# A change to a kernel

A Trainium2 kernel in Tile for eight cores. Each change is traced through the code before it is run; then its result is given, and at the end why.

## The inputs

From the reference program:

~~~python
kernel_name = 'mk_flamingo_gated_d1_seqx_r4_59b707'
~~~

The reference program's inputs, by name, type and shape, before any split over the cores:

~~~text
x: bfloat16 [4, 512, 256]
ctx_1024: bfloat16 [4, 512, 256]
g_xattn: bfloat16 [1]
g_ffn: bfloat16 [1]
L0_xattn_wq: bfloat16 [256, 256]
L0_xattn_bq: bfloat16 [256]
L0_xattn_wk: bfloat16 [256, 256]
L0_xattn_bk: bfloat16 [256]
L0_xattn_wv: bfloat16 [256, 256]
L0_xattn_bv: bfloat16 [256]
L0_ffn_Wq: bfloat16 [256, 256]
L0_ffn_Wk_c: bfloat16 [256, 64]
L0_ffn_Wv_c: bfloat16 [256, 64]
L0_ffn_Wk: bfloat16 [64, 256]
L0_ffn_Wv: bfloat16 [64, 256]
L0_ffn_Wo: bfloat16 [256, 256]
L0_ffn_W_shared_in: bfloat16 [256, 1024]
L0_ffn_W_shared_out: bfloat16 [512, 256]
L0_ffn_W1_shared: bfloat16 [256, 1024]
L0_ffn_W2_experts: bfloat16 [8, 512, 256]
L0_ffn_Wg_gate: bfloat16 [256, 2]
L0_ffn_We_gate: bfloat16 [256, 8]
L0_ffn_group_bias: bfloat16 [2]
L0_ffn_expert_bias: bfloat16 [8]
L0_ffn_norm1_w: bfloat16 [256]
L0_ffn_norm2_w: bfloat16 [256]
~~~

## The kernel

This version passes the check below.

~~~python
import numpy as np
import ml_dtypes
import concourse.bass as bass
import concourse.tile as tile
from concourse.masks import make_identity
from concourse import mybir
from concourse.libnrt import (
    PhysicalAddress,
    get_dma_mask_from_physical,
    logical_to_physical_core_id,
)
from concourse.kernels.custom_comms.operand import DstId, remote_transfer
F32 = mybir.dt.float32
F16 = mybir.dt.float16
BF = mybir.dt.bfloat16
AF = mybir.ActivationFunctionType
OP = mybir.AluOpType
AX = mybir.AxisListType
BATCH = ("core_a", "core_b")
def input_shard_spec():
    return {
        "x": (BATCH, "hbm", None),
        "ctx_1024": (BATCH, None, None),
    }
def _tables():
    ident = np.eye(128)
    mask = np.zeros((128, 8, 128), np.float32)
    for h in range(8):
        mask[h * 16:(h + 1) * 16, h, :] = 1
    p = np.arange(128) % 16
    inv = 1.0 / 10000.0 ** (np.arange(0, 16, 2, dtype=np.float32) / 16)
    ang = np.arange(512, dtype=np.float32)[None, :] * inv[p // 2][:, None].astype(np.float32)
    rope = np.stack([np.cos(ang), np.sin(ang)], 1).reshape(128, 2, 2, 256)
    rope = np.ascontiguousarray(rope.transpose(2, 0, 1, 3)).astype(np.float32)
    return ident, mask, rope
def _engines(mask, n, skip=0):
    es = [e for e in range(16) if mask >> e & 1 and not skip >> e & 1][:n]
    assert len(es) == n
    return sum(1 << e for e in es)
SHIFT2 = 24.0
SUM_MAX = 1e25
class Kern:
    def __init__(self, tc, ins, outs):
        self.tc, self.nc, self.ins, self.outs = tc, tc.nc, ins, outs
    def load(self):
        nc, ins, cp = self.nc, self.ins, self.cp
        _, mask, rope = _tables()
        t = lambda shape, dt, name: cp.tile(shape, dt, name=name)
        I = lambda k: ins["L0_xattn_" + k]
        Fn = lambda k: ins["L0_ffn_" + k]
        bc = lambda ap, n: ap[:].rearrange("(o n) -> o n", o=1).broadcast_to([128, n])
        rows = lambda ap: ap[:, :].rearrange("(c p) o -> p c o", p=128)
        self.x_bf = t([128, 2, 256], BF, "x_bf")
        nc.sync.dma_start(out=self.x_bf[:], in_=ins["x"][0].rearrange("(c p) d -> p c d", p=128))
        self.wnat = {k: t([128, 2, 256], BF, "n" + k) for k in ("wk", "wq", "wv")}
        nc.scalar.dma_start(out=self.wnat["wk"][:], in_=rows(I("wk")))
        self.ctx = t([128, 4, 256], BF, "ctx")
        nc.sync.dma_start(out=self.ctx[:], in_=ins["ctx_1024"][0].rearrange("(c p) d -> p c d", p=128))
        self.bias = t([128, 3, 256], BF, "bias")
        nc.sync.dma_start(out=self.wnat["wq"][:], in_=rows(I("wq")))
        nc.sync.dma_start(out=self.bias[:, 1, :], in_=bc(I("bk"), 256))
        nc.sync.dma_start(out=self.bias[:, 0, :], in_=bc(I("bq"), 256))
        self.mask = t([128, 8, 128], F16, "mask")
        nc.sync.dma_start(out=self.mask[:], in_=nc.inline_tensor(mask.astype(np.float16), name="hmask")[:])
        nc.sync.dma_start(out=self.wnat["wv"][:], in_=rows(I("wv")))
        nc.sync.dma_start(out=self.bias[:, 2, :], in_=bc(I("bv"), 256))
        self.warm = t([128, 1], F32, "warm")
        nc.vector.memset(self.warm[:], 0.0)
        nc.scalar.activation(self.warm[:], self.warm[:], AF.Exp)
        self.ident = t([128, 128], BF, "ident")
        make_identity(nc, self.ident[:])
        self.identh = t([128, 128], F16, "identh")
        nc.gpsimd.tensor_copy(self.identh[:], self.ident[:])
        self.eps = t([128, 1], F32, "eps")
        nc.vector.memset(self.eps[:], 1e-6)
        self.mhalf = t([128, 2], F32, "mhalf")
        nc.gpsimd.memset(self.mhalf[:], -0.5)
        self.avg = t([128, 1], BF, "avg")
        nc.vector.memset(self.avg[:], 1.0 / 128)
        self.idle = t([128, 512], BF, "idle")
        nc.vector.memset(self.idle[:], 0.0)
        self.keep_warm(6)
        self.one = t([128, 1], BF, "one")
        nc.vector.memset(self.one[:], 1.0)
        self.g = t([128, 2], BF, "g")
        self.tg = t([128, 2], F32, "tg")
    def load_late(self):
        nc, ins, cp = self.nc, self.ins, self.cp
        rope = _tables()[2]
        t = lambda shape, dt, name: cp.tile(shape, dt, name=name)
        Fn = lambda k: ins["L0_ffn_" + k]
        bc = lambda ap, n: ap[:].rearrange("(o n) -> o n", o=1).broadcast_to([128, n])
        rows = lambda ap: ap[:, :].rearrange("(c p) o -> p c o", p=128)
        self.Wc = t([128, 2, 128], BF, "Wc")
        nc.sync.dma_start(out=self.Wc[:, :, 0:64], in_=rows(Fn("Wk_c")))
        nc.sync.dma_start(out=self.Wc[:, :, 64:128], in_=rows(Fn("Wv_c")))
        self.Wkv = t([128, 256], BF, "Wkv")
        nc.sync.dma_start(out=self.Wkv[0:64, :], in_=Fn("Wk")[:, :])
        nc.sync.dma_start(out=self.Wkv[64:128, :], in_=Fn("Wv")[:, :])
        self.Wq = t([128, 2, 256], BF, "Wq")
        nc.sync.dma_start(out=self.Wq[:], in_=rows(Fn("Wq")))
        self.rope = t([128, 2, 256], F32, "rope")
        half = nc.sync.partition_id() % 2
        rt = nc.inline_tensor(rope, name="ropetab")
        nc.sync.dma_start(out=self.rope[:], in_=rt[bass.ds(half, 1)].rearrange("o p a t -> (o p) a t"))
        self.Wo = t([128, 2, 256], BF, "Wo")
        nc.sync.dma_start(out=self.Wo[:], in_=rows(Fn("Wo")))
        nc.gpsimd.dma_start(out=self.g[:, 0:1], in_=bc(ins["g_xattn"], 1))
        nc.gpsimd.dma_start(out=self.g[:, 1:2], in_=bc(ins["g_ffn"], 1))
        self.n1 = t([128, 256], BF, "n1")
        nc.gpsimd.dma_start(out=self.n1[:], in_=bc(Fn("norm1_w"), 256))
        self.n2 = t([128, 256], BF, "n2")
        nc.gpsimd.dma_start(out=self.n2[:], in_=bc(Fn("norm2_w"), 256))
        self.Wg = t([128, 2, 10], BF, "Wg")
        nc.gpsimd.dma_start(out=self.Wg[:, :, 0:2], in_=rows(Fn("Wg_gate")))
        nc.gpsimd.dma_start(out=self.Wg[:, :, 2:10], in_=rows(Fn("We_gate")))
        self.gb = t([128, 10], BF, "gb")
        nc.gpsimd.dma_start(out=self.gb[:, 0:2], in_=bc(Fn("group_bias"), 2))
        nc.gpsimd.dma_start(out=self.gb[:, 2:10], in_=bc(Fn("expert_bias"), 8))
        self.W1 = t([128, 2, 1024], BF, "W1")
        nc.sync.dma_start(out=self.W1[:], in_=rows(Fn("W1_shared")))
        self.Ws = t([128, 2, 1024], BF, "Ws")
        nc.sync.dma_start(out=self.Ws[:], in_=rows(Fn("W_shared_in")))
        self.Wso = t([128, 4, 256], BF, "Wso")
        nc.sync.dma_start(out=self.Wso[:], in_=rows(Fn("W_shared_out")))
        self.W2 = t([128, 8, 4, 256], BF, "W2")
        for j in range(4):
            nc.sync.dma_start(
                out=self.W2[:, 2 * j:2 * j + 2], in_=Fn("W2_experts")[2 * j:2 * j + 2].rearrange("e (c p) d -> p e c d", p=128))
    def evac(self, eng, dst, src, scale=1.0):
        nc = self.nc
        if eng == "act":
            nc.scalar.activation(dst, src, AF.Copy, scale=scale)
        elif scale == 1.0:
            nc.vector.tensor_copy(dst, src)
        else:
            nc.vector.tensor_scalar(dst, src, scale, None, op0=OP.mult)
    def wtile(self, shape, dt, name):
        return self.wp.tile(shape, dt, name=name, tag="w")
    def stile(self, shape, dt, name):
        return self.scp.tile(shape, dt, name=name, tag="s")
    def ftile(self, shape, dt, name):
        return self.fp.tile(shape, dt, name=name, tag="f")
    def otile(self, shape, dt, name):
        return self.op.tile(shape, dt, name=name, tag="o")
    def transpose2(self, dst, src, eng, ps=None):
        nc = self.nc
        if ps is None:
            ps = self.wtile([128, 2, 128], F16, "tps")
        for c in range(2):
            nc.tensor.transpose(ps[:, c, :], src[:, c * 128:(c + 1) * 128], self.identh[:])
        self.evac(eng, dst, ps[:])
    def qblocks(self, dst, qT, grp):
        src = qT.rearrange("p (o t) -> p o t", o=1).broadcast_to([128, 8, 128])
        self.nc.vector.tensor_tensor(dst[:, grp], src, self.mask[:], op=OP.mult)
    def keep_warm(self, n):
        ps = self.wtile([128, 512], F32, "warm_ps")
        for _ in range(n):
            self.nc.tensor.matmul(ps[:], lhsT=self.idle[:, 0:128], rhs=self.idle[:], start=True, stop=True)
    def S(self, i):
        nc = self.nc
        qblk, grp, kt, _, _, _, shift = self.steps[i]
        s = self.stile([128, 8, 128], F32, "s_ps")
        for a in range(2):
            nc.tensor.matmul(s[:, 4 * a:4 * a + 4, :], lhsT=kt(), rhs=qblk()[:, grp, 4 * a:4 * a + 4, :], start=True, stop=True)
        p = self.pp.tile([128, 8, 128], BF, name="p_sb")
        self.exp = nc.scalar.activation(p[:], s[:], AF.Exp, bias=-shift).ins
        self.probs[i] = p
    def P(self, i):
        nc = self.nc
        _, grp, _, v, o_ps, first, _ = self.steps[i]
        p = self.probs.pop(i)
        for h in range(8):
            nc.tensor.matmul(o_ps()[:, grp * 8 + h, :], lhsT=p[:, h, :], rhs=v()[:, grp * 8 + h, :],
                             start=first and h == 0, stop=True, skip_group_check=True)
    def normalized(self, o, o_ps, grp, slot):
        nc = self.nc
        rc = self.rcs[:, slot, grp * 8:grp * 8 + 8].rearrange("p (h o) -> p h o", o=1)
        nc.vector.reciprocal(rc, o_ps[:, grp * 8:grp * 8 + 8, 16:17])
        nc.vector.tensor_tensor(o.rearrange("p (h e) -> p h e", h=8), o_ps[:, grp * 8:grp * 8 + 8, 0:16],
                                rc.broadcast_to([128, 8, 16]), op=OP.mult)
    def start(self):
        tc, nc = self.tc, self.nc
        t = lambda shape, dt, name: self.cp.tile(shape, dt, name=name)
        self.rcs = t([128, 4, 16], F32, "rcs")
        st = t([128, 2, 6], F32, "bst")
        mv = t([128, 2, 2], F32, "bmv")
        rs = t([128, 2], F32, "brs")
        for qt in range(2):
            nc.vector.bn_stats(st[:, qt, :], self.x_bf[:, qt, :])
        for qt in range(2):
            nc.vector.bn_aggr(mv[:, qt, :], st[:, qt, :])
        nc.vector.tensor_scalar(rs[:], mv[:, :, 1], 1e-5, None, op0=OP.add)
        self.pow0 = nc.gpsimd.tensor_tensor(rs[:], rs[:], self.mhalf[:], op=OP.pow).ins
        wT = {}
        wT["wk"] = self.wtrans("wk", self.wtile, "act")
        ctxT = t([128, 2, 512], BF, "ctxT")
        cps = []
        for ic in range(2):
            cps.append(self.stile([128, 512], BF, "cps"))
            for c in range(4):
                nc.tensor.transpose(cps[ic][:, c * 128:(c + 1) * 128], self.ctx[:, c, ic * 128:(ic + 1) * 128], self.ident[:])
        self.evac("act", ctxT[:, 0, :], cps[0][:])
        wT["wq"] = self.wtrans("wq", self.wtile, "act")
        xn = t([128, 2, 256], F16, "xn")
        xnT = t([128, 2, 256], F16, "xnT")
        xps = self.otile([128, 2, 2, 128], F16, "xps")
        for qt in range(2):
            nc.vector.tensor_scalar(xn[:, qt, :], self.x_bf[:, qt, :], mv[:, qt, 0:1], rs[:, qt:qt + 1],
                                    op0=OP.subtract, op1=OP.mult)
            for c in range(2):
                nc.tensor.transpose(xps[:, c, qt, :], xn[:, qt, c * 128:(c + 1) * 128], self.identh[:])
        nc.vector.tensor_copy(ctxT[:, 1, :], cps[1][:])
        nc.vector.tensor_copy(xnT[:], xps[:].rearrange("p c q t -> p c (q t)"))
        bps = self.otile([128, 4], F32, "bps")
        bcol = t([128, 4], F32, "bcol")
        for j in range(4):
            nc.tensor.matmul(bps[:, j:j + 1], lhsT=self.bias[:, j // 2, (j % 2) * 128:(j % 2 + 1) * 128], rhs=self.avg[:],
                             start=True, stop=True, skip_group_check=True)
        nc.vector.tensor_copy(bcol[:], bps[:])
        kT = [t([128, 512], F16, "kT%d" % g) for g in range(2)]
        qT = [t([128, 256], F16, "qT%d" % g) for g in range(2)]
        self.qblk = [[t([128, 2, 8, 128], F16, "qblk%d%d" % (a, i)) for i in range(2)] for a in range(2)]
        self.kT1 = kT
        self.v1 = [t([128, 16, 17], BF, "v%d" % c) for c in range(4)]
        for c in range(4):
            nc.gpsimd.memset(self.v1[c][:, :, 16:17], 1.0)
        for qt in range(2):
            nc.gpsimd.memset(self.vv[qt][0][:, :, 16:17], 1.0)
        def kq(grp):
            gs = slice(grp * 128, (grp + 1) * 128)
            ps = self.wtile([128, 512], F32, "pk")
            for ic in range(2):
                nc.tensor.matmul(ps[:], lhsT=wT["wk"][:, ic, gs], rhs=ctxT[:, ic, :], start=(ic == 0), stop=(ic == 1))
            nc.scalar.activation(kT[grp][:], ps[:], AF.Identity, bias=bcol[:, 2 + grp:3 + grp])
            ps = self.wtile([128, 256], F32, "pq")
            for ic in range(2):
                nc.tensor.matmul(ps[:], lhsT=wT["wq"][:, ic, gs], rhs=xnT[:, ic, :], start=(ic == 0), stop=(ic == 1))
            nc.vector.tensor_scalar(qT[grp][:], ps[:], bcol[:, grp:grp + 1], 0.25, op0=OP.add, op1=OP.mult)
            self.qblocks(self.qblk[0][0], qT[grp][:, 0:128], grp)
        def values(c):
            ps = self.wtile([128, 256], F32, "pv")
            for ic in range(2):
                nc.tensor.matmul(ps[:], lhsT=ctxT[:, ic, c * 128:(c + 1) * 128], rhs=wT["wv"][:, ic, :],
                                 start=(ic == 0), stop=(ic == 1))
            nc.vector.tensor_tensor(self.v1[c][:, :, 0:16], ps[:].rearrange("p (h e) -> p h e", h=16),
                                    self.bias[:, 2, :].rearrange("p (h e) -> p h e", h=16), op=OP.add)
        kq(0)
        kq(1)
        wT["wv"] = self.wtrans("wv", self.otile, "act")
        self.S(0)
        self.S(1)
        values(0)
        values(1)
        values(2)
        self.S(2)
        self.P(0)
        values(3)
        self.S(3)
        self.P(1)
        for grp in range(2):
            self.qblocks(self.qblk[0][1], qT[grp][:, 128:256], grp)
    def wtrans(self, k, pool, eng):
        nc = self.nc
        ps = pool([128, 2, 256], BF, "wps")
        for oc in range(2):
            for ic in range(2):
                nc.tensor.transpose(ps[:, ic, oc * 128:(oc + 1) * 128],
                                    self.wnat[k][:, oc, ic * 128:(ic + 1) * 128], self.ident[:])
        w = self.cp.tile([128, 2, 256], BF, name="T" + k)
        self.evac(eng, w[:], ps[:])
        return w
    def compose(self):
        nc = self.nc
        with self.tc.issue_after(self.exp):
            nc.scalar.activation(self.tg[:], self.g[:], AF.Tanh)
        t = lambda shape, dt, name: self.cp.tile(shape, dt, name=name)
        pair = lambda ap: ap.rearrange("p (a two) -> p a two", two=2)
        ps = self.wtile([128, 2, 128], BF, "pwc")
        for ic in range(2):
            nc.tensor.transpose(ps[:, ic, :], self.Wc[:, ic, :], self.ident[:])
        WcT = t([128, 2, 128], BF, "WcT")
        nc.vector.tensor_copy(WcT[:], ps[:])
        yield
        self.Wkr = t([128, 2, 2, 256], F16, "Wkr")
        self.Wvf = t([128, 2, 256], F16, "Wvf")
        for ic in range(2):
            ps = self.wtile([128, 256], F32, "pwk")
            nc.tensor.matmul(ps[:], lhsT=WcT[0:64, ic, :], rhs=self.Wkv[0:64, :], start=True, stop=True)
            nc.vector.tensor_copy(self.Wkr[:, ic, 0, :], ps[:])
            d, s = pair(self.Wkr[:, ic, 1, :]), pair(self.Wkr[:, ic, 0, :])
            nc.gpsimd.tensor_scalar(d[:, :, 0], s[:, :, 1], -1.0, None, op0=OP.mult)
            nc.gpsimd.tensor_copy(d[:, :, 1], s[:, :, 0])
            ps = self.wtile([128, 256], F32, "pwv")
            nc.tensor.matmul(ps[:], lhsT=WcT[64:128, ic, :], rhs=self.Wkv[64:128, :], start=True, stop=True)
            nc.vector.tensor_copy(self.Wvf[:, ic, :], ps[:])
            yield
        self.Wqr = t([128, 2, 2, 256], BF, "Wqr")
        with self.tc.issue_after(self.pow0):
            for ic in range(2):
                nc.gpsimd.tensor_scalar(self.Wqr[:, ic, 0, :], self.Wq[:, ic, :], 0.25, None, op0=OP.mult)
                d, s = pair(self.Wqr[:, ic, 1, :]), pair(self.Wqr[:, ic, 0, :])
                nc.gpsimd.tensor_scalar(d[:, :, 0], s[:, :, 1], -1.0, None, op0=OP.mult)
                nc.gpsimd.tensor_copy(d[:, :, 1], s[:, :, 0])
            self.n2g = t([128, 256], F32, "n2g")
            nc.gpsimd.tensor_scalar(self.n2g[:], self.n2[:], self.tg[:, 1:2], None, op0=OP.mult)
    def middle(self, qt, exchange=True):
        nc, sp = self.nc, self.sp
        ev = "act" if qt else "dve"
        x1 = self.x1[qt]
        st = sp.tile([128, 2, 6], F32, name="cst")
        o = sp.tile([128, 256], F32, name="o_sb")
        for grp in range(2):
            gs = slice(grp * 128, (grp + 1) * 128)
            self.normalized(o[:, gs], self.o1[qt], grp, qt)
            nc.vector.scalar_tensor_tensor(x1[:, gs], o[:, gs], self.tg[:, 0:1], self.x_bf[:, qt, gs], op0=OP.mult, op1=OP.add)
            nc.vector.bn_stats(st[:, grp, :], x1[:, gs])
            if grp == 0:
                yield
        mv = sp.tile([128, 2], F32, name="cmv")
        nc.vector.bn_aggr(mv[:], st[:])
        rs = sp.tile([128, 1], F32, name="crs")
        nc.vector.tensor_scalar(rs[:], mv[:, 1:2], 1e-5, None, op0=OP.add)
        nc.gpsimd.tensor_tensor(rs[:], rs[:], self.mhalf[:, 0:1], op=OP.pow)
        srch = sp.tile([128, 256], F16, name="srch")
        nc.vector.tensor_scalar(srch[:], x1[:], mv[:, 0:1], rs[:], op0=OP.subtract, op1=OP.mult)
        yield
        srcT = sp.tile([128, 2, 128], F16, name="srcT")
        self.transpose2(srcT[:], srch[:], ev)
        yield
        rt = self.rope[:, :, qt * 128:(qt + 1) * 128].rearrange("p (o a) t -> p o a t", o=1).broadcast_to([128, 2, 2, 128])
        kown, vown = self.kk[qt][0], self.vv[qt][0]
        self.rotated(kown[:], self.Wkr, srcT, rt)
        ps = self.wtile([128, 256], F32, "pv2")
        for ic in range(2):
            nc.tensor.matmul(ps[:], lhsT=srcT[:, ic, :], rhs=self.Wvf[:, ic, :], start=(ic == 0), stop=(ic == 1))
        self.evac(ev, vown[:, :, 0:16], ps[:].rearrange("p (h e) -> p h e", h=16))
        if exchange:
            self.send([qt], self.cc.sems[qt])
        yield
        q2T = sp.tile([128, 2, 128], F16, name="q2T")
        self.rotated(q2T[:], self.Wqr, srcT, rt)
        for grp in range(2):
            self.qblocks(self.qblk[1][qt], q2T[:, grp, :], grp)
        nc.gpsimd.tensor_scalar(self.src[qt][:], x1[:], mv[:, 0:1], rs[:], op0=OP.subtract, op1=OP.mult)
    def rotated(self, dst, w, srcT, rt):
        nc = self.nc
        ps = self.wtile([128, 2, 2, 128], F32, "prot")
        for grp in range(2):
            for a in range(2):
                for ic in range(2):
                    nc.tensor.matmul(ps[:, grp, a, :], lhsT=w[:, ic, a, grp * 128:(grp + 1) * 128], rhs=srcT[:, ic, :],
                                     start=(ic == 0), stop=(ic == 1), skip_group_check=True)
        m = self.sp.tile([128, 2, 2, 128], F16, name="rot")
        nc.vector.tensor_tensor(m[:], ps[:], rt, op=OP.mult)
        nc.vector.tensor_tensor(dst, m[:, :, 0, :], m[:, :, 1, :], op=OP.add)
    def arms(self):
        for arm in self.tc.SwitchCoreId([mybir.EngineType.Pool], n=256):
            par = arm.node_id_4 & 1
            phys = [logical_to_physical_core_id(arm.logical - arm.logical % 8 + r, par, trn_type="TRN2") for r in range(8)]
            yield arm, phys, arm.logical % 8
    def send(self, qts, sem):
        cc = self.cc
        for arm, phys, me in self.arms():
            pa = PhysicalAddress.from_phys(phys[me ^ 1])
            mask = get_dma_mask_from_physical(phys[me], phys[me ^ 1])
            to = [DstId(rid=arm.pa.rid, pnc=pa.pnc)]
            m1 = _engines(mask, 8)
            m2 = _engines(mask, 8, m1)
            for qt in qts:
                (kown, koth), (vown, voth) = self.kk[qt], self.vv[qt]
                cc.remote_dma_fused([
                    remote_transfer(dst_ids=to, dma_engine_mask=m1, remote_sem=sem.sem, src=kown[:], dst=koth[:]),
                    remote_transfer(dst_ids=to, dma_engine_mask=m2, remote_sem=sem.sem, src=vown[:], dst=voth[:]),
                ])
        cc.wait_inc(sem, 16 * len(qts), acquire=[a for qt in qts for a in (self.kk[qt][1][:], self.vv[qt][1][:])])
    def rms_scale(self, u, name, eng):
        nc, sp = self.nc, self.sp
        junk = sp.tile([128, 256], BF, name="junk")
        ss = sp.tile([128, 1], F32, name="ss" + name)
        if eng == "act":
            nc.scalar.activation(junk[:], u, AF.Square, scale=1.0 / 16, accum_out=ss[:])
        else:
            nc.vector.scalar_tensor_tensor(junk[:], u, 1.0 / 256, u, op0=OP.mult, op1=OP.mult, accum_out=ss[:])
        rs = sp.tile([128, 1], F32, name="rr" + name)
        nc.vector.tensor_scalar(rs[:], ss[:], 1e-6, None, op0=OP.add)
        nc.gpsimd.tensor_tensor(rs[:], rs[:], self.mhalf[:, 0:1], op=OP.pow)
        return rs
    def hidden(self, w, fT, name, qt):
        nc = self.nc
        tile = self.wtile if self.fp is None else self.ftile
        ps = [tile([128, 4, 128], F32, name + "ab"[a]) for a in range(2)]
        for a in range(2):
            for c in range(4):
                for ic in range(2):
                    nc.tensor.matmul(ps[a][:, c, :], lhsT=w[:, ic, a * 512 + c * 128:a * 512 + (c + 1) * 128],
                                     rhs=fT[:, ic, :], start=(ic == 0), stop=(ic == 1), skip_group_check=True)
        return ps
    def swiglu(self, ps, name, pool):
        nc, sp = self.nc, self.sp
        th = sp.tile([128, 4, 128], F32, name="th")
        self.tanh = nc.scalar.activation(th[:], ps[0][:, :, :], AF.Tanh, scale=0.5).ins
        h = sp.tile([128, 4, 128], BF, name="hT" + name)
        u = sp.tile([128, 4, 128], F32, name="su")
        nc.vector.scalar_tensor_tensor(u[:], th[:], 1.0, ps[0][:, :, :], op0=OP.add, op1=OP.mult)
        if pool:
            bb = sp.tile([128, 4, 128], F32, name="bb")
            nc.scalar.activation(bb[:], ps[1][:, :, :], AF.Copy, scale=0.5)
            nc.gpsimd.tensor_tensor(h[:], u[:], bb[:], op=OP.mult)
        else:
            nc.vector.scalar_tensor_tensor(h[:], u[:], 0.5, ps[1][:, :, :], op0=OP.mult, op1=OP.mult)
        return h
    def gates(self, fT, tile):
        nc, sp = self.nc, self.sp
        ps = tile([128, 10], F32, "pg")
        for ic in range(2):
            nc.tensor.matmul(ps[:], lhsT=fT[:, ic, :], rhs=self.Wg[:, ic, :], start=(ic == 0), stop=(ic == 1))
        lg = sp.tile([128, 10], F32, name="lg")
        nc.vector.tensor_tensor(lg[:], ps[:], self.gb[:], op=OP.add)
        yield
        ng = sp.tile([128, 1], F32, name="ng")
        nc.vector.tensor_reduce(ng[:], lg[:, 0:2], axis=AX.X, op=OP.max, negate=True)
        pen = sp.tile([128, 2], F32, name="pen")
        nc.vector.tensor_scalar(pen[:, 0:1], lg[:, 0:1], lg[:, 1:2], -1e30, op0=OP.is_lt, op1=OP.mult)
        nc.vector.tensor_scalar(pen[:, 1:2], lg[:, 0:1], lg[:, 1:2], -1e30, op0=OP.is_ge, op1=OP.mult)
        eg = sp.tile([128, 2], F32, name="eg")
        sg = sp.tile([128, 1], F32, name="sg")
        nc.scalar.activation(eg[:], lg[:, 0:2], AF.Exp, bias=ng[:], accum_out=sg[:])
        le = sp.tile([128, 2, 4], F32, name="le")
        nc.vector.tensor_tensor(le[:], lg[:, 2:10].rearrange("p (a b) -> p a b", a=2),
                                pen[:].rearrange("p (a o) -> p a o", o=1).broadcast_to([128, 2, 4]), op=OP.add)
        lef = le[:].rearrange("p a b -> p (a b)")
        yield
        m8 = sp.tile([128, 8], F32, name="m8")
        nc.vector.max(m8[:], lef)
        yield
        ne = sp.tile([128, 1], F32, name="ne")
        nc.vector.tensor_scalar(ne[:], m8[:, 0:1], -1.0, None, op0=OP.mult)
        nc.vector.memset(m8[:, 2:8], 3e38)
        ee = sp.tile([128, 8], F32, name="ee")
        se = sp.tile([128, 1], F32, name="se")
        nc.scalar.activation(ee[:], lef, AF.Exp, bias=ne[:], accum_out=se[:])
        rep = sp.tile([128, 8], F32, name="rep")
        nc.vector.match_replace(out=rep[:], in_to_replace=m8[:], in_values=lef, imm_value=3.3e38)
        yield
        den = sp.tile([128, 1], F32, name="den")
        nc.vector.tensor_tensor(den[:], sg[:], se[:], op=OP.mult)
        nc.vector.reciprocal(den[:], den[:])
        keep = sp.tile([128, 8], F32, name="keep")
        nc.vector.scalar_tensor_tensor(keep[:], rep[:], 3.2e38, ee[:], op0=OP.is_ge, op1=OP.mult)
        yield
        w = sp.tile([128, 8], F32, name="wexp")
        nc.vector.tensor_scalar(w[:], keep[:], den[:], None, op0=OP.mult)
        self.wexp = w
    def ffn(self, qt):
        nc, sp = self.nc, self.sp
        ev = "act" if qt else "dve"
        tile = self.wtile
        sa = sp.tile([128, 256], F16, name="sa")
        for grp in range(2):
            self.normalized(sa[:, grp * 128:(grp + 1) * 128], self.o2[qt], grp, 2 + qt)
            yield
        saT = sp.tile([128, 2, 128], F16, name="saT")
        self.transpose2(saT[:], sa[:], ev, tile([128, 2, 128], F16, "tps"))
        yield
        ps = tile([128, 256], F32, "po")
        for ic in range(2):
            nc.tensor.matmul(ps[:], lhsT=saT[:, ic, :], rhs=self.Wo[:, ic, :], start=(ic == 0), stop=(ic == 1))
        u = sp.tile([128, 256], F32, name="u1")
        nc.vector.tensor_tensor(u[:], ps[:], self.src[qt][:], op=OP.add)
        yield
        rs = self.rms_scale(u[:], "a", ev)
        f = sp.tile([128, 256], F16, name="f16")
        nc.vector.scalar_tensor_tensor(f[:], u[:], rs[:], self.n1[:], op0=OP.mult, op1=OP.mult)
        fT = sp.tile([128, 2, 128], F16, name="fT")
        self.transpose2(fT[:], f[:], ev, tile([128, 2, 128], F16, "tps"))
        yield
        for _ in self.gates(fT, tile):
            pass
        w = self.wexp
        h = self.swiglu(self.hidden(self.W1, fT, "h1", qt), "r", False)
        yield
        sh = self.swiglu(self.hidden(self.Ws, fT, "h2", qt), "s", True)
        if qt == 1:
            dm = sp.tile([128, 1], F32, name="dm")
            with self.tc.issue_after(self.tanh):
                nc.scalar.activation(dm[:], self.eps[:], AF.Sqrt)
        yield
        ps = (self.otile if qt else self.wtile)([128, 256], F32, "psh")
        nc.tensor.matmul(ps[:], lhsT=self.identh[:], rhs=f[:], start=True, stop=False)
        acc = sp.tile([128, 256], F32, name="acc")
        first = True
        for b in range(4):
            ep = self.ftile([128, 2, 256], F32, "pe")[:, :, :]
            for c in range(4):
                nc.tensor.matmul(ep, lhsT=h[:, c, :], rhs=self.W2[:, 2 * b:2 * b + 2, c, :], start=(c == 0), stop=(c == 3))
            ys = []
            for j in range(2):
                e = 2 * b + j
                if b % 2 == 0:
                    y = sp.tile([128, 256], F16, name="ye%d" % j)
                    nc.scalar.activation(y[:], ep[:, j, :], AF.Copy, scale=w[:, e:e + 1])
                    ys.append(y)
                elif first:
                    first = False
                    nc.vector.tensor_scalar(acc[:], ep[:, j, :], w[:, e:e + 1], None, op0=OP.mult)
                else:
                    nc.vector.scalar_tensor_tensor(acc[:], ep[:, j, :], w[:, e:e + 1], acc[:], op0=OP.mult, op1=OP.add)
            if b % 2 == 0:
                held = ys
            else:
                for y in held:
                    nc.tensor.matmul(ps[:], lhsT=self.identh[:], rhs=y[:], start=False, stop=False)
            yield
        for c in range(4):
            nc.tensor.matmul(ps[:], lhsT=sh[:, c, :], rhs=self.Wso[:, c, :], start=False, stop=(c == 3))
        nc.vector.tensor_tensor(acc[:], ps[:], acc[:], op=OP.add)
        if qt == 0:
            rs = self.rms_scale(acc[:], "b", "dve")
        else:
            ss = sp.tile([128, 1], F32, name="ssb1")
            junk = sp.tile([128, 256], BF, name="junk")
            nc.scalar.activation(junk[:], acc[:], AF.Square, scale=1.0 / 16, accum_out=ss[:])
            sq = sp.tile([128, 1], F32, name="sqb")
            nc.scalar.activation(sq[:], ss[:], AF.Sqrt, bias=self.eps[:])
            rs = sp.tile([128, 1], F32, name="rsb")
            nc.vector.reciprocal(rs[:], sq[:])
        z = sp.tile([128, 256], F32, name="z")
        nc.vector.tensor_tensor(z[:], acc[:], self.n2g[:], op=OP.mult)
        yield
        nc.vector.scalar_tensor_tensor(self.yout[qt][:], z[:], rs[:], self.x1[qt][:], op0=OP.mult, op1=OP.add)
    def gather(self, sems, eng):
        tc, nc, cc = self.tc, self.nc, self.cc
        for arm, phys, me in self.arms():
            pa = PhysicalAddress.from_phys(phys[0])
            mask = _engines(get_dma_mask_from_physical(phys[me], phys[0]), 8)
            for qt in range(2):
                cc.remote_dma(self.every[qt][:, me], self.yout[qt][:], remote_sem=sems[qt], pid=pa.pnc,
                              routing_id=arm.pa.rid, dma_engine_mask=mask)
            if me == 0:
                for qt in range(2):
                    cc.wait_inc(sems[qt], 64, acquire=[self.every[qt][:]])
        out = self.outs[0][:, :, :].rearrange("a b d -> (a b d)").rearrange("(r c p d) -> c p r d", r=8, c=2, p=128)
        with tc.If(nc.partition_id() == 0):
            for qt in range(2):
                eng.dma_start(out=out[qt], in_=self.every[qt][:])
    def check_sums(self):
        nc, cc = self.nc, self.cc
        t = lambda shape, dt, name: self.cp.tile(shape, dt, name=name)
        rcs = self.rcs[:].rearrange("p a b -> p (a b)")
        ok = t([128, 64], F32, "ok")
        nc.vector.tensor_scalar(ok[:], rcs, 1.0 / SUM_MAX, None, op0=OP.is_ge)
        both = t([128, 64], F32, "okboth")
        cnt = t([128, 1], F32, "okcnt")
        nc.vector.scalar_tensor_tensor(both[:], rcs, SUM_MAX, ok[:], op0=OP.is_le, op1=OP.mult, accum_out=cnt[:])
        cntb = t([128, 1], BF, "okcntb")
        nc.vector.tensor_copy(cntb[:], cnt[:])
        ps = self.wtile([1, 1], F32, "okps")
        nc.tensor.matmul(ps[:], lhsT=cntb[:], rhs=self.one[:], start=True, stop=True)
        mine = t([1, 16], F32, "okmine")
        nc.vector.tensor_copy(mine[:], ps[:].broadcast_to([1, 16]))
        cc.remote_dma_broadcast_einops(self.okall[:], mine[:], remote_sem=cc.sems[4], repeat="R p f -> S p R f")
    def redo_if_unsafe(self):
        nc, tc, cc = self.nc, self.tc, self.cc
        t = lambda shape, dt, name: self.cp.tile(shape, dt, name=name)
        cc.wait_inc(cc.sems[4], 16, acquire=[self.okall[:]])
        tot = t([1, 1], F32, "oktot")
        nc.vector.tensor_reduce(tot[:], self.okall[:, :, 0], axis=AX.X, op=OP.add)
        bad = t([1, 1], mybir.dt.int32, "bad")
        nc.vector.tensor_scalar(bad[:], tot[:], 8 * 128 * 64 - 0.5, None, op0=OP.is_lt)
        rv = nc.values_load(bad[0:1, 0:1], min_val=0, max_val=1)
        with tc.If(rv > 0):
            self.redo()
    def attend_exact(self, qblk, kts, vts):
        nc, sp = self.nc, self.sp
        o_ps = self.otile([128, 16, 17], F32, "o_ps")
        for h in range(16):
            s = self.ftile([128, 512], F32, "sx")
            for j, kt in enumerate(kts):
                nc.tensor.matmul(s[:, j * 128:(j + 1) * 128], lhsT=qblk[:, h // 8, h % 8, :],
                                 rhs=kt[h // 8], start=(j == 0), stop=(j == 3), skip_group_check=True)
            mx = sp.tile([128, 1], F32, name="mx")
            nc.vector.tensor_reduce(mx[:], s[:], axis=AX.X, op=OP.max, negate=True)
            p = sp.tile([128, 512], BF, name="px")
            nc.scalar.activation(p[:], s[:], AF.Exp, bias=mx[:])
            pt = self.wtile([128, 4, 128], BF, "ptx")
            for j in range(4):
                nc.tensor.transpose(pt[:, j, :], p[:, j * 128:(j + 1) * 128], self.ident[:])
            ptb = sp.tile([128, 4, 128], BF, name="ptx_sb")
            nc.vector.tensor_copy(ptb[:], pt[:])
            for j in range(4):
                nc.tensor.matmul(o_ps[:, h, :], lhsT=ptb[:, j, :], rhs=vts[j][:, h, :],
                                 start=(j == 0), stop=(j == 3), skip_group_check=True)
        return o_ps
    def redo(self):
        cc = self.cc
        chunk = lambda g, c: self.kT1[g][:, c * 128:(c + 1) * 128]
        for qt in range(2):
            self.o1[qt] = self.attend_exact(self.qblk[0][qt], [[chunk(g, c) for g in range(2)] for c in range(4)], self.v1)
            for _ in self.middle(qt, False):
                pass
        self.send([0, 1], cc.sems[5])
        kts = [[self.kk[q][o][:, g, :] for g in range(2)] for o in range(2) for q in range(2)]
        vts = [self.vv[q][o] for o in range(2) for q in range(2)]
        for qt in range(2):
            self.o2[qt] = self.attend_exact(self.qblk[1][qt], kts, vts)
            for _ in self.ffn(qt):
                pass
        self.gather([cc.sems[6], cc.sems[7]], self.nc.gpsimd)
    def run(self):
        nc = self.nc
        t = lambda shape, dt, name: self.cp.tile(shape, dt, name=name)
        self.x1 = [t([128, 256], F32, "x1_%d" % i) for i in range(2)]
        self.src = [t([128, 256], F32, "src%d" % i) for i in range(2)]
        self.o1, self.o2, self.probs, self.steps = {}, {}, {}, []
        def acc(store, qt):
            def get():
                if qt not in store:
                    store[qt] = self.otile([128, 16, 17], F32, "o_ps")
                return store[qt]
            return get
        for qt in range(2):
            for grp in range(2):
                for c in range(4):
                    self.steps.append((lambda qt=qt: self.qblk[0][qt], grp,
                                       lambda grp=grp, c=c: self.kT1[grp][:, c * 128:(c + 1) * 128],
                                       lambda c=c: self.v1[c], acc(self.o1, qt), grp == 0 and c == 0, 0.0))
        for qt in range(2):
            for kq in range(2):
                for oth in range(2):
                    for grp in range(2):
                        self.steps.append((lambda qt=qt: self.qblk[1][qt], grp,
                                           lambda kq=kq, oth=oth, grp=grp: self.kk[kq][oth][:, grp, :],
                                           lambda kq=kq, oth=oth: self.vv[kq][oth], acc(self.o2, qt),
                                           (kq, oth, grp) == (0, 0, 0), SHIFT2))
        self.spool = self.tc.psum_pool(name="sps", bufs=2)
        self.scp = self.spool.__enter__()
        E = mybir.EngineType
        S, P = self.S, self.P
        with self.tc.manual_schedule(engines={E.Activation, E.DVE, E.PE, E.Pool, E.SP}):
            self.load()
            self.start()
            self.load_late()
        with self.tc.manual_schedule(engines={E.PE}):
            m = [self.middle(0), self.middle(1)]
            comp = self.compose()
            f = [self.ffn(0), self.ffn(1)]
            def go(g, n=1):
                for _ in range(n):
                    next(g, None)
            at = {5: [comp], 6: [comp], 7: [comp], 8: [comp], 6.5: [m[0]], 9: [m[0]], 12: [m[0]], 13: [m[0]], 14: [m[0]]}
            for i in range(4, 18):
                S(i)
                P(i - 2)
                if i in at:
                    go(at[i][0])
                if i == 6 or i == 16:
                    go(m[i // 16])
            go(m[1])
            S(18)
            P(16)
            S(19)
            P(17)
            P(18)
            self.keep_warm(4)
            go(m[1])
            P(19)
            go(m[1], 2)
            for i in range(20, 32):
                S(i)
                if i >= 22:
                    P(i - 2)
                if i in (24, 25, 26, 27, 30, 31):
                    go(f[0])
            P(30)
            go(f[1])
            P(31)
            go(f[1])
            self.spool.__exit__(None, None, None)
            with self.tc.psum_pool(name="fps", bufs=4) as self.fp:
                for k, n in [(0, 1), (1, 1), (0, 1), (1, 1), (0, 2), (1, 3), (0, 9), (1, 20)]:
                    go(f[k], n)
                    if k == 1 and n == 3:
                        self.check_sums()
                self.gather(self.cc.sems[2:4], nc.sync)
        with self.tc.psum_pool(name="xps", bufs=4) as self.fp:
            self.redo_if_unsafe()
def kernel(tc, ins, outs):
    nc = tc.nc
    k = Kern(tc, ins, outs)
    with (
        tc.sbuf_pool(name="const", bufs=1) as k.cp,
        tc.sbuf_pool(name="work", bufs=2) as k.sp,
        tc.sbuf_pool(name="probs", bufs=4) as k.pp,
        tc.psum_pool(name="wps", bufs=3) as k.wp,
        tc.psum_pool(name="ops", bufs=1) as k.op,
    ):
        k.fp = None
        t = lambda shape, dt, name: k.cp.tile(shape, dt, name=name)
        k.kk = [[t([128, 2, 128], F16, "k%d%d" % (i, a)) for a in range(2)] for i in range(2)]
        k.vv = [[t([128, 16, 17], BF, "vv%d%d" % (i, a)) for a in range(2)] for i in range(2)]
        k.every = [t([128, 8, 256], BF, "every%d" % i) for i in range(2)]
        k.yout = [t([128, 256], BF, "yout%d" % i) for i in range(2)]
        k.okall = t([1, 8, 16], F32, "okall")
        shared = [k.okall[:], *[a[:] for a in k.every], *[k.kk[i][1][:] for i in range(2)], *[k.vv[i][1][:] for i in range(2)]]
        with tc.collective(replica_groups=[list(range(8))], shared_outs=shared, sems=8) as k.cc:
            k.run()
~~~

## The check

Each version is built for the chip and then run in the instruction-level simulator with its race detector on. The run must end, and the outputs must be finite and agree with the reference within bounds. A version can fail by a data race, a semaphore race, a deadlock, NaN or inf, wrong values, a read of memory that it has not written, or a refusal by the build. The simulator fills memory that was never written with NaN and refuses most reads of bytes that still belong to an earlier tile. Tile gives a tile its slot at its first write; tiles of one tag take their slots in the order in which the code first writes them, while other ready work may be reordered; a deadlock over slots is found when the kernel is built.

## Change 1, to the kernel above

~~~diff
--- before.py
+++ after.py
@@ -567,7 +567,7 @@
         tot = t([1, 1], F32, "oktot")
         nc.vector.tensor_reduce(tot[:], self.okall[:, :, 0], axis=AX.X, op=OP.add)
         bad = t([1, 1], mybir.dt.int32, "bad")
-        nc.vector.tensor_scalar(bad[:], tot[:], 8 * 128 * 64 - 0.5, None, op0=OP.is_lt)
+        nc.vector.tensor_scalar(bad[:], tot[:], 8 * 128 * 64 + 0.5, None, op0=OP.is_lt)
         rv = nc.values_load(bad[0:1, 0:1], min_val=0, max_val=1)
         with tc.If(rv > 0):
             self.redo()
~~~

### Trace

1. There is one hunk, in `redo_if_unsafe`: the threshold in `nc.vector.tensor_scalar(bad[:], tot[:], ..., op0=OP.is_lt)` goes from 65535.5 to 65536.5. It touches `bad` [1,1] int32 and, through `rv`, whether `tc.If(rv > 0)` runs `self.redo()`. No shape, tag, bank or semaphore changes in the text.

2. What value does `tot` hold? `ok` is 1 for each of 64 columns of `rcs` inside its bounds, and `accum_out=cnt` sums 64 per partition. 64 is exact in `cntb` (bf16), the matmul with `one` gives 128*64 = 8192, and eight cores give 65536. Previously 65536 < 65535.5 was false. Now 65536 < 65536.5 is true, and both numbers are exact in fp32. `bad` is 1, inside `max_val=1`. Every core therefore takes the redo, uniformly, on every run. The question becomes whether the redo is right at run time, since its code was already built.

3. First attention: `attend_exact(self.qblk[0][qt], ...)`. `qblk[0]`, `kT1` and `v1` are const tiles that nothing overwrites after `start`. For h=0, `sx` is 512 fp32, one bank; j=0 has `start=True`, and j=1..3 write other columns whose bits that start cleared, so they overwrite. For h=9, index `h // 8`=1, `h % 8`=1 selects the right block; h=15 gives 1,7. The row maximum is negated and used as the bias, so each exponent is at most 0. The result closes finite.

4. `o_ps` is 16*17*4 = 1088 bytes in one bank. Each head's j=0 clears the bank's bits but not the data, and the previous head has already finished its four matmuls. PE matmuls complete in program order, and the Trainium skill's PSUM page says that start clears bits only. Closed.

5. Are PSUM slots enough? wps 3 + ops 1 + xps 4 = 8 banks; sps and fps have exited. `o1[0]` is consumed by `middle(0, False)` before `o1[1]` takes the single "o" slot; in `ffn(1)`, `psh` comes after both `normalized` reads of `o2[1]`. No cycle.

6. `middle(qt, False)` rewrites `x1`, `kk[qt][0]`, `vv[qt][0]`, `qblk[1]` and `src` from `x_bf`, which is intact. Column 16 of `vown` keeps its 1.0, because only 0:16 is written. `tg`, `Wkr`, `Wvf`, `Wqr` and `rope` are const.

7. `send([0, 1], cc.sems[5])` waits for 32: two fused sends at the 16 that the single-qt send waits for. Semaphore 5 is fresh. Could a peer overwrite `kk[q][1]` while the first pass still reads it? The peer must first see all eight contributions on `sems[4]`; each depends on `rcs` slots 2 and 3, written after the `o2` matmuls that read `koth` and `voth`. Closed by `cc.wait_inc(cc.sems[4], 16, ...)`.

8. `kts` and `vts` iterate o then q in the same order, so keys and values match; softmax does not depend on key order. Dropping SHIFT2 cancels in `normalized`. `ffn` repeats the same code with `fp` set to xps; `pe` and `hidden` fit one bank each.

9. The second `gather` uses `sems[6]` and `sems[7]`, fresh, waiting for 64 = 8 senders times 8 engines. `eng` is gpsimd, and the output is written a second time with values close to the first. Local reuse of `yout`, `every` and the output is tracked by Tile's access history.

10. Can core 5's second remote write into core 0's `every` meet core 0's first `eng.dma_start(out=out[qt], in_=self.every[qt][:])`? The `sems[4]` broadcast is issued before the first `gather`, so it does not order that read, and the redo `send` links only pairs. What could order it is the collective's own readiness signalling for `shared_outs`, which lists each `every`; peers of a collective wait for ready signals. The body of `remote_dma` is left out, so the printed lines show no certain fault, only this open edge.

11. Numbers: the exact path takes the true maximum and keeps the same dtypes, so agreement should be at least as good as the fast path. There is one extra pass and no loop, so a hang has no visible cause.

12. Weighing: the redo runs always, costs time, and recomputes the same answer. The riskiest access is the second remote write to `every` against core 0's first output DMA, covered by `shared_outs` if its ready signals order it. The forecast is a pass, with a data race as the main alternative.

Verdict before the run: it passes the check (chance of passing: 70 in 100).

### Result

The version failed with a data race.

~~~text
concourse.bass_interp.WorkerRaceCondition: Worker process crashed during simulation: 1 (exit code 1)
Worker 1 raised bass_rust.RaceCondition: Multi-core race on every0_117: prior op issued by core 0, current op issued by core 0 (detected on core 0)
WRITE(every0_117) without proper synchronization with prior op READ(every0_117) that updates DMAHW7_88 to 48, but this WRITE only waited on DMAHW7_88 >= 32. The prior op is SDMA packets on HWDGE queue of SP (qSPDynamicHW) engines 0,1,2,3,4,5,6,7,8,9,10,11,12,13,14,15 (#22 on engine 0).
Prior Instruction I-2346 :  SP DMACopy wait:S[DMAHW7_88]>=32 out=[dt.bfloat16@out_set:[[256, 128], [65536, 8], [1, 256]]] in=[dt.bfloat16@every0_117_set:[[2048, 128], [256, 8], [1, 256]]] queue=qSPDynamicHW mode=Copy oob_is_err=True cce_op=AluOpType.bypass single_packet=False ant_dge_precooked=True  update:S[DMAHW7_88]+=16 layer=timed_kernel
Current Instruction I-4617 :  PL RemoteDMAHostgenTriggerAnt wait:S[monotonic_255]>=R[Pool_monotonic_255_cnt] out=[dt.bfloat16@every0_117_set:[[2048, 128], [1, 256]]] in=[dt.bfloat16@yout0_119_set:[[256, 128], [1, 256]]] local_sem_update=SyncUpdate(sync_type='semaphore', id=109, ant_name='DMAHOSTGEN0_88', update_mode='sem-add-imm', update_value=8, update_reg=None) dma_engine_masks=[255] alu_ops=[0] n_srcs=[1] n_dsts=[1] dst_core_ids=[4] dst_routing_ids=[0] dst_write_sems=[107] dst_write_sem_names=['collective_6_88'] src_core_ids=[256] src_read_sems=[256] src_read_sem_names=['']  layer=timed_ker [cut]
Prior Instruction Traceback:
File "kernel.py", line 707, in kernel
k.run()
File "kernel.py", line 685, in run
self.gather(self.cc.sems[2:4], nc.sync)
File "kernel.py", line 546, in gather
eng.dma_start(out=out[qt], in_=self.every[qt][:])
~~~

## Trying a fix

Step 10 left this edge open: core 0's own redo write into `every0` (collective_6, `sems[6]`) meets its first output read, I-2346, which ends at DMAHW7_88 48, while only 32 was waited for. `every[1]` has the same slip. Separate destinations for the redo's gather remove both.

~~~diff
--- before.py
+++ after.py
@@ -607,4 +607,5 @@
             for _ in self.ffn(qt):
                 pass
+        self.every = self.every[2:]
         self.gather([cc.sems[6], cc.sems[7]], self.nc.gpsimd)
     def run(self):
@@ -700,5 +701,5 @@
         k.kk = [[t([128, 2, 128], F16, "k%d%d" % (i, a)) for a in range(2)] for i in range(2)]
         k.vv = [[t([128, 16, 17], BF, "vv%d%d" % (i, a)) for a in range(2)] for i in range(2)]
-        k.every = [t([128, 8, 256], BF, "every%d" % i) for i in range(2)]
+        k.every = [t([128, 8, 256], BF, "every%d" % i) for i in range(4)]
         k.yout = [t([128, 256], BF, "yout%d" % i) for i in range(2)]
         k.okall = t([1, 8, 16], F32, "okall")
~~~

The redo's gather writes tiles 2 and 3, which the first gather never touches, and `shared_outs` lists them through its loop over `k.every`. They add 8 KiB per partition, which should fit. The always-run redo still starts on the raised threshold. The remaining risk is the second write of the output, whose order rests on tracking of the DRAM tensor, or another fault hidden behind this one. Chance of passing: 82 in 100.

The patched version passed the check.

The run confirms that redo pushes into tiles 2 and 3 pass, though not on a chip. It is a cure: no redo push reuses bytes that the first output copies read, and the raised threshold still forces the redo. It gives up 8 KiB of SBUF per partition. That `every[1]` needed it was not tested alone. The edge that step 10 left open was core 5's push, not core 0's own push that the message names. A signal after core 0's output reads, awaited by all senders, is another place to mend.

## Why change 1 failed

The rule is that a push into a landing buffer must be ordered after the last read of that buffer, on the receiving core too. The message names the pair: core 0's redo push into its own `every[0]` waited for 32 on `DMAHW7_88`, while the first output copy's read ends at 48. `acquire=` orders only core 0's later local accesses, and `sems[6]` and `sems[7]` count arrivals. Before the change `redo` never ran with all sums good.

On a chip only the checker objects, likely: a push landing early could tear only the first copy to `out`, which the second gather's copy then rewrites, provided Tile orders those two writes.

The trace in hindsight. Step 9 went wrong: "Local reuse of `yout`, `every` and the output is tracked by Tile's access history." For `every` this was assumed; core 0 also sends to itself through `cc.remote_dma(self.every[qt][:, me], ...)`, and no printed line ties that push to the earlier read. Step 10 found the right buffer and read but looked only at a peer's write, then let `shared_outs` and unseen ready signals carry the pass. Listing what follows `eng.dma_start` shows no wait on its completion before the second push.

Step 7's close is imprecise: `cc.wait_inc` holds no engine. The order comes from `tensor_reduce` reading `okall` and `values_load` feeding `tc.If`. Step 2 is right: 65536 is exact and the redo always runs. The counts 32 and 64 also hold. The patched version still takes the redo and passes, which supports steps 3 to 6 and 8, and the order that step 7 relies on, in the simulator.

To carry over. When a change makes a rarely taken second pass run, list each landing buffer it pushes into again, including the core's push to itself, and find what orders each push after the first pass's last read of it, be it a wait or a chain of dependences; an arrival count on a fresh semaphore does not supply that order.
